# Per-slab token transpose moved from the tensor engine to a DRAM re-cut plus vector-engine 32×32 transposes, with earlier row gathers

A Trainium2 kernel in raw Bass, reviewed for correctness before it was run.

## The reference

~~~python
import numpy as np
import jax
import jax.numpy as jnp
def _softmax(x, axis=-1):
    return jax.nn.softmax(x, axis=axis)
def _gelu(x):
    return jax.nn.gelu(x, approximate=True)
def _silu(x):
    return jax.nn.silu(x)
def _sigmoid(x):
    return jax.nn.sigmoid(x)
def _layernorm(x, axis=-1, eps=1e-05):
    m = jnp.mean(x, axis=axis, keepdims=True)
    v = jnp.var(x, axis=axis, keepdims=True)
    return (x - m) / jnp.sqrt(v + eps)
def _scatter_add(tgt, idx, src, axis=0):
    return tgt.at[idx].add(src)
def _segment_sum(src, seg, n):
    return jax.ops.segment_sum(src, seg, n)
kernel_name = 'mk_adaln_ffn_d1_seqx_r2_fff9f0'
def setup_inputs(seed: int=0):
    np.random.seed(seed)
    _w = jnp.asarray
    def _rec_inputs():
        import jax
        import jax.numpy as jnp
        _rk = jax.random.key(seed)
        x = -0.0003929 + 0.9999 * jax.random.normal(jax.random.fold_in(_rk, 1), (4, 1024, 512), jnp.float32)
        _lenS = 1024 - jax.random.randint(jax.random.fold_in(_rk, 7), (4,), 0, max(1, 1024 // 4) + 1, jnp.int32)
        _lenS2 = 1024 - jax.random.randint(jax.random.fold_in(_rk, 8), (4,), 0, max(1, 1024 // 4) + 1, jnp.int32)
        cond_256 = -0.0209273 + 1.04763 * jax.random.normal(jax.random.fold_in(_rk, 11), (4, 128), jnp.float32)
        return (x, cond_256)
    x, cond_256 = _rec_inputs()
    def _L0_cond_setup():
        import jax, jax.numpy as jnp
        import numpy as np
        EPS = 1e-08
        def hamilton(q1, q2):
            w1, x1, y1, z1 = (q1[..., i, :] for i in range(4))
            w2, x2, y2, z2 = (q2[..., i, :] for i in range(4))
            w = w1 * w2 - x1 * x2 - y1 * y2 - z1 * z2
            x = w1 * x2 + x1 * w2 + y1 * z2 - z1 * y2
            y = w1 * y2 - x1 * z2 + y1 * w2 + z1 * x2
            z = w1 * z2 + x1 * y2 - y1 * x2 + z1 * w2
            return jnp.stack([w, x, y, z], axis=-2)
        def _normalize(q):
            return q / jnp.sqrt(jnp.sum(q * q, axis=0, keepdims=True) + EPS)
        key = jax.random.key(seed)
        k1, k2, k3, k4 = jax.random.split(key, 4)
        B, T, d_model = (4, 2048, 512)
        quat_dim = d_model // 4
        x = jax.random.normal(k1, (B, T, d_model), dtype=jnp.float32)
        q_left = jax.random.normal(k2, (4, quat_dim), dtype=jnp.float32)
        q_right = jax.random.normal(k3, (4, quat_dim), dtype=jnp.float32)
        spectral_gate = jax.random.uniform(k4, (1, 1, 1, quat_dim), dtype=jnp.float32)
        return {'x': x, 'q_left': q_left, 'q_right': q_right, 'spectral_gate': spectral_gate}
    _L0_cond_all = _L0_cond_setup()
    _L0_cond_in = {k: v for k, v in _L0_cond_all.items() if k in ('q_right', 'spectral_gate')}
    del _L0_cond_all
    def _L0_ffn_setup():
        import jax, jax.numpy as jnp
        import numpy as np
        E = 8
        K = 2
        D = 512
        H = 2048
        CAP_FACTOR = 1.0
        key = jax.random.key(seed)
        ks = jax.random.split(key, 5)
        x = jax.random.normal(ks[0], (4, 1024, D), jnp.float32)
        gate_w = jax.random.normal(ks[1], (E, D), jnp.float32) * 0.02
        fc1_w = jax.random.normal(ks[2], (E, H, D), jnp.float32) * 0.02
        fc1_b = jnp.zeros((E, 1, H), jnp.float32)
        fc2_w = jax.random.normal(ks[3], (E, H, D), jnp.float32) * 0.02
        fc2_b = jnp.zeros((E, 1, D), jnp.float32)
        return {'x': x, 'gate_w': gate_w, 'fc1_w': fc1_w, 'fc1_b': fc1_b, 'fc2_w': fc2_w, 'fc2_b': fc2_b}
    _L0_ffn_all = _L0_ffn_setup()
    _L0_ffn_in = {k: v for k, v in _L0_ffn_all.items() if k in ('gate_w', 'fc1_w', 'fc1_b', 'fc2_w', 'fc2_b')}
    del _L0_ffn_all
    return {'x': x, 'cond_256': cond_256, 'L0_cond_q_right': _L0_cond_in['q_right'], 'L0_cond_spectral_gate': _L0_cond_in['spectral_gate'], 'L0_ffn_gate_w': _L0_ffn_in['gate_w'], 'L0_ffn_fc1_w': _L0_ffn_in['fc1_w'], 'L0_ffn_fc1_b': _L0_ffn_in['fc1_b'], 'L0_ffn_fc2_w': _L0_ffn_in['fc2_w'], 'L0_ffn_fc2_b': _L0_ffn_in['fc2_b']}
def reference(x, cond_256, L0_cond_q_right, L0_cond_spectral_gate, L0_ffn_gate_w, L0_ffn_fc1_w, L0_ffn_fc1_b, L0_ffn_fc2_w, L0_ffn_fc2_b):
    import jax
    import jax.numpy as jnp
    def _L0_cond_ref(x, q_left, q_right, spectral_gate):
        import jax, jax.numpy as jnp
        import numpy as np
        EPS = 1e-08
        def hamilton(q1, q2):
            w1, x1, y1, z1 = (q1[..., i, :] for i in range(4))
            w2, x2, y2, z2 = (q2[..., i, :] for i in range(4))
            w = w1 * w2 - x1 * x2 - y1 * y2 - z1 * z2
            x = w1 * x2 + x1 * w2 + y1 * z2 - z1 * y2
            y = w1 * y2 - x1 * z2 + y1 * w2 + z1 * x2
            z = w1 * z2 + x1 * y2 - y1 * x2 + z1 * w2
            return jnp.stack([w, x, y, z], axis=-2)
        def _normalize(q):
            return q / jnp.sqrt(jnp.sum(q * q, axis=0, keepdims=True) + EPS)
        B, T, d_model = x.shape
        quat_dim = d_model // 4
        x_quat = x.reshape(B, T, 4, quat_dim)
        x_spectral = jnp.fft.fft(x_quat, axis=1)
        x_filtered = jnp.fft.ifft(x_spectral * spectral_gate, axis=1).real.astype(x.dtype)
        q_left_n = _normalize(q_left)
        q_right_n = _normalize(q_right)
        conj_sign = jnp.array([1.0, -1.0, -1.0, -1.0], dtype=x.dtype)[:, None]
        q_right_conj = q_right_n * conj_sign
        x_right = hamilton(x_filtered, q_right_conj)
        x_rotated = hamilton(q_left_n, x_right)
        return x_rotated.reshape(B, T, d_model)
    def _L0_ffn_ref(x, gate_w, fc1_w, fc1_b, fc2_w, fc2_b):
        import jax, jax.numpy as jnp
        import numpy as np
        E = 8
        K = 2
        D = 512
        H = 2048
        CAP_FACTOR = 1.0
        B, S, Dm = x.shape
        xf = x.reshape(-1, Dm)
        N = xf.shape[0]
        cap = int(K * CAP_FACTOR * ((N + E - 1) // E))
        logits = xf @ gate_w.T
        scores = jax.nn.softmax(logits, axis=-1)
        topv, topi = jax.lax.top_k(scores, K)
        gates = topv / jnp.sum(topv, axis=-1, keepdims=True)
        offset = jnp.zeros((E,), jnp.int32)
        locs = []
        for j in range(K):
            mask = jax.nn.one_hot(topi[:, j], E, dtype=jnp.int32)
            loc_in = jnp.cumsum(mask, axis=0) - 1 + offset[None, :]
            locs.append(jnp.take_along_axis(loc_in, topi[:, j:j + 1], axis=1)[:, 0])
            offset = offset + mask.sum(axis=0)
        loc = jnp.stack(locs, axis=1)
        valid = loc < cap
        flat_idx = jnp.where(valid, topi * cap + loc, 0)
        w = valid.astype(xf.dtype)
        disp = jnp.zeros((E * cap, Dm), xf.dtype)
        disp = disp.at[flat_idx.reshape(-1)].add((xf[:, None, :] * w[:, :, None]).reshape(-1, Dm))
        de = disp.reshape(E, cap, Dm)
        h = jax.nn.relu(jnp.einsum('ecd,ehd->ech', de, fc1_w) + fc1_b)
        eo = jnp.einsum('ech,ehd->ecd', h, fc2_w) + fc2_b
        gathered = eo.reshape(E * cap, Dm)[flat_idx]
        out = jnp.sum(gathered * (gates * w)[:, :, None], axis=1)
        return out.reshape(B, S, Dm)
    x = x + _L0_ffn_ref(_L0_cond_ref(x, cond_256, L0_cond_q_right, L0_cond_spectral_gate), L0_ffn_gate_w, L0_ffn_fc1_w, L0_ffn_fc1_b, L0_ffn_fc2_w, L0_ffn_fc2_b)
    return x
_drawn_inputs = setup_inputs
def setup_inputs(seed=0):
    import zlib
    import numpy as np
    out = dict(_drawn_inputs(seed))
    spreads = {'L0_ffn_fc1_b': (0.0, 0.1), 'L0_ffn_fc2_b': (0.0, 0.1)}
    factors = {}
    for name, (base, spread) in spreads.items():
        noise = np.random.default_rng([zlib.crc32(name.encode()), seed]).standard_normal(out[name].shape)
        drawn = base * np.exp(spread * noise) if base else spread * noise
        out[name] = jnp.asarray(drawn.astype(out[name].dtype))
    for name, factor in factors.items():
        out[name] = (out[name] * factor).astype(out[name].dtype)
    return out
~~~

## The kernel before

This version passed the check below.

Parts that the change does not touch are left out, as marked.

~~~python
from contextlib import ExitStack
import concourse.bass as bass
from concourse import mybir
F32 = mybir.dt.float32
F32R = mybir.dt.float32r
I32 = mybir.dt.int32
BF16 = mybir.dt.bfloat16
ACT = mybir.ActivationFunctionType
ALU = mybir.AluOpType
X = mybir.AxisListType.X
ds = bass.ds
P = 128
def program(nc, x, cond, q_right, spectral, gate_w, fc1_w, fc1_b, fc2_w, fc2_b, out):
    B, S, D = x.shape
    E, H, _ = fc1_w.shape
    TOKENS = B * S
    TOPK = 2
    CAP = TOPK * (TOKENS // E)
    Q = D // P
    TJ = TOKENS // P
    HT = H // P
    SLAB = 512
    SB = SLAB // P
    SLABS = CAP // SLAB
    BLOCKS = E * CAP // P
    NS = E * SLABS
    STEPS = SLABS * HT
    AHEAD = 2
    RAW = 2
    HALF = SLAB // 2
    ROT_AT = (4, 6, 9, 11)
    FINISH_AT = (8, 13)
    PRE_AT = (7, 10, 12, 14)
    XC = 4
    CHUNKS = TJ // XC
    XBUF = 4
    LAG = 3
    UNITS = CHUNKS * Q
    JH = TJ // 2
    FIRST = 3 * SLABS
    BLK = 32
    W1_DMAS = P // BLK
    SKIP = 2 * TOKENS
    x_rows = x.rearrange("b s d -> (b s) d")
    x_tiles = x_rows.rearrange("(p j) d -> p j d", j=TJ)
    out_rows = out.rearrange("b s d -> (b s) d")
    out_tiles = out_rows.rearrange("(p j) d -> p j d", j=TJ)
    w1_rows = fc1_w.rearrange("e h d -> (e h) d")
    w2_rows = fc2_w.rearrange("e h d -> (e h) d")
    b2_rows = fc2_b.rearrange("e a d -> (e a) d")
    gates_dram = nc.dram_tensor("gates_dram", [TOKENS * E, 1], F32, kind="Internal").ap()
    ctx = ExitStack()
    with ctx:
        def sb(name, shape, dt=F32, where=ctx):
            return where.enter_context(nc.sbuf_tensor(name, shape, dt))
        def sem(name):
            return ctx.enter_context(nc.semaphore(name))
        ident = sb("ident", [P, P])
        rot = sb("rot", [P, Q, Q])
        b1T = sb("b1T", [P, E * HT])
        gather_row = sb("gather_row", [P, BLOCKS], I32)
        scatter_row = sb("scatter_row", [P, BLOCKS], I32)
        gate_row = sb("gate_row", [P, BLOCKS], I32)
# ... lines 64 to 134 left out
        yT_hi = sb("yT_hi", [P, 2, Q, SLAB], F32R)
        yT_lo = sb("yT_lo", [P, 2, Q, SLAB], F32R)
        h_hi = sb("h_hi", [P, 2, SLAB], F32R)
        h_lo = sb("h_lo", [P, 2, SLAB], F32R)
        h_full = sb("h_full", [P, SLAB])
        x_blk = sb("x_blk", [P, 2, D])
        y_half = sb("y_half", [P, Q, HALF])
        y_half2 = sb("y_half2", [P, Q, HALF])
        rows = sb("rows", [P, SB, D])
        b2_bc = sb("b2_bc", [P, D])
        gate_now = sb("gate_now", [P, SB])
        gather_now = sb("gather_now", [P, 2, SB], I32)
        scatter_now = sb("scatter_now", [P, 2, SB], I32)
        gate_at_now = sb("gate_at_now", [P, 2, SB], I32)
        b1_next = sb("b1_next", [P, HT])
        b1_now = sb("b1_now", [P, HT])
        eo = ctx.enter_context(nc.psum_tensor("eo", [P, SB, D], F32))
        hp = ctx.enter_context(nc.psum_tensor("hp", [P, 2, SLAB], F32))
        wp = ctx.enter_context(nc.psum_tensor("wp", [P, Q, P], F32))
        xp = ctx.enter_context(nc.psum_tensor("xp", [P, 2, HALF], F32))
# ... lines 155 to 162 left out
        eo_half = eo[:, :, :].rearrange("p a (b n) -> p (a b) n", b=2)
        small_in, gw_in, b1_in = sem("small_in"), sem("gw_in"), sem("b1_in")
        x_in0 = [sem(f"x_in0_{q}") for q in range(Q)]
        x_in = [x_in0] + [[sem(f"x_in{c}")] for c in range(1, CHUNKS)]
        x0_in = [sem(f"x0_in{b}") for b in range(SB)]
        out_init = sem("out_init")
        w1_in = [sem(f"w1_in{c}") for c in range(RAW)]
        w2_in = [sem(f"w2_in{c}") for c in range(RAW)]
        consts_ready, pool_chain, now_ready = sem("consts_ready"), sem("pool_chain"), sem("now_ready")
        small_T, b1_T, b1_kept = sem("small_T"), sem("b1_T"), sem("b1_kept")
        squares_ready, norms_ready, grot_ready = sem("squares_ready"), sem("norms_ready"), sem("grot_ready")
        xT_ps, xT_hi_ready, xT_ready, xT_used = sem("xT_ps"), sem("xT_hi_ready"), sem("xT_ready"), sem("xT_used")
        logitsT_kept, logits_T = sem("logitsT_kept"), sem("logits_T")
        y0_begun, part_ready = sem("y0_begun"), sem("part_ready")
        shifted, exps_ready, counts_ready, ahead_ready = (
            sem("shifted"), sem("exps_ready"), sem("counts_ready"), sem("ahead_ready"))
        gates_ready, gates_stored = sem("gates_ready"), sem("gates_stored")
        hot_t_ready, hots_p_ready = sem("hot_t_ready"), sem("hots_p_ready")
        hots_ready, hots_used, slots_ready = sem("hots_ready"), sem("hots_used"), sem("slots_ready")
        tables_ready, signs_ready = sem("tables_ready"), sem("signs_ready")
        dve_chain = sem("dve_chain")
        w1_T, w1_hi_ready, w1_ready = sem("w1_T"), sem("w1_hi_ready"), sem("w1_ready")
        w2_hi_ready, w2_ready = sem("w2_hi_ready"), sem("w2_ready")
        blk_in = [sem(f"blk_in{c}") for c in range(2)]
        x_T, rotated, y_hi_ready, y_ready = sem("x_T"), sem("rotated"), sem("y_hi_ready"), sem("y_ready")
        fc1_done, fc2_done = sem("fc1_done"), sem("fc2_done")
        h_hi_ready, h_full_ready, h_ready = sem("h_hi_ready"), sem("h_full_ready"), sem("h_ready")
        rows_in, b2_in, rows_out = sem("rows_in"), sem("b2_in"), sem("rows_out")
        pre_done, sums_ready, b1_taken, b1_found = (
            sem("pre_done"), sem("sums_ready"), sem("b1_taken"), sem("b1_found"))
        def experts(eng, body):
            with eng.Fori(0, E - 1) as e:
                body(e, False)
            body(E - 1, True)
        block = ctx.enter_context(nc.Block())
        @block.sync
        def _(sp):
            sp.dma_start(small[0:Q, :], cond).then_inc(small_in, 16)
            sp.dma_start(small[Q:2 * Q, :], q_right).then_inc(small_in, 16)
            sp.dma_start(small[2 * Q:2 * Q + 1, :], spectral.rearrange("a b c d -> (a b c) d")).then_inc(small_in, 16)
            sp.dma_start(gw_nat[:, :], gate_w).then_inc(gw_in, 16)
            for q in range(Q):
                sp.dma_start(x_all[:, 0:XC, q * P:(q + 1) * P], x_tiles[:, 0:XC, q * P:(q + 1) * P]).then_inc(x_in0[q], 16)
            sp.dma_start(b1_nat[:, :], fc1_b.rearrange("e a (t p) -> (e a t) p", p=P)).then_inc(b1_in, 16)
            for c in range(1, CHUNKS):
                tiles = slice(XC * c, XC * (c + 1))
                sp.dma_start(x_all[:, tiles, :], x_tiles[:, tiles, :]).then_inc(x_in[c][0], 16)
            def load_w1(row, c):
                tile = w1_rows[ds(row, P), :].rearrange("(hq r) (k dq c) -> dq r k hq c", r=BLK, k=Q, c=BLK)
                for dq in range(P // BLK):
                    part = w1_raw[dq * BLK:(dq + 1) * BLK, c, :].rearrange("r (k hq c) -> r k hq c", k=Q, c=BLK)
                    sp.dma_start(part, tile[dq]).then_inc(w1_in[c], 16)
            for n in range(RAW):
                load_w1(n * P, n)
                sp.dma_start(w2_raw[:, n, :], w2_rows[n * P:(n + 1) * P, :]).then_inc(w2_in[n], 16)
            for c in range(CHUNKS):
                tiles = slice(XC * c, XC * (c + 1))
                for arrived in x_in[c]:
                    sp.wait_ge(arrived, 16)
                sp.dma_start(out_tiles[:, tiles, :], x_all[:, tiles, :]).then_inc(out_init, 16)
            with sp.Fori(1, E * HT // RAW) as m:
                for c in range(RAW):
                    sp.wait_ge(w1_T, RAW * m + (c - RAW + 1))
                    load_w1(m * (RAW * P) + c * P, c)
                    sp.wait_ge(w2_ready, RAW * m + (c - RAW + 1))
                    sp.dma_start(w2_raw[:, c, :], w2_rows[ds(m * (RAW * P) + c * P, P), :]).then_inc(w2_in[c], 16)
        @block.gpsimd
        def _(pool):
            chain = [0]
            def link(ins):
                chain[0] += 1
                ins.then_inc(pool_chain, 1)
                pool.wait_ge(pool_chain, chain[0])
            link(pool.memset(ident[:, :], 0.0))
            pool.affine_select(out=ident[:, :], in_=ident[:, :], compare_op=ALU.not_equal, fill=1.0, base=0,
                               pattern=[[-1, P]], channel_multiplier=1).then_inc(consts_ready, 1)
            link(pool.memset(sign[:, :, :, :], 1.0))
            NEGATIVE = (((0, 1), (0, 2), (0, 3), (1, 2), (2, 3), (3, 1)), ((1, 0), (1, 2), (2, 0), (2, 3), (3, 0), (3, 1)))
            for a in range(2):
                for i, j in NEGATIVE[a]:
                    ins = pool.memset(sign[:, a, i, j:j + 1], -1.0)
            ins.then_inc(signs_ready, 1)
            pool.iota(part_i[:, :], pattern=[[0, 1]], base=0, channel_multiplier=1)
            pool.iota(j1[:, :], pattern=[[1, TJ]], base=1, channel_multiplier=0, allow_small_or_imprecise_dtypes=True)
            pool.iota(first_i[:, :], pattern=[[-1, E]], base=E, channel_multiplier=0)
            pool.iota(expert_i[:, :], pattern=[[1, E], [0, BLOCKS // E]], base=0, channel_multiplier=0)
            pool.iota(base_i[:, :], pattern=[[CAP, E]], base=0, channel_multiplier=0).then_inc(consts_ready, 1)
            pool.iota(value[:, :, :], pattern=[[1, P], [0, TJ]], base=0, channel_multiplier=0,
                      allow_small_or_imprecise_dtypes=True)
# ... lines 252 to 254 left out
            pool.affine_select(out=before[:, :], in_=ones[:, :], compare_op=ALU.is_gt, fill=0.0, base=0,
                               pattern=[[1, P]], channel_multiplier=-1).then_inc(consts_ready, 1)
            pool.wait_ge(slots_ready, 1)
            for b in range(SB):
                pool.indirect_dma_start(
                    rows[:, b, :], None, x_rows,
                    bass.IndirectOffsetOnAxis(ap=gather_row[:, b:b + 1], axis=0)).then_inc(x0_in[b], 16)
            pool.wait_ge(gates_ready, 1)
            pool.dma_start(gates_dram.rearrange("(p j e) a -> p j (e a)", j=TJ, e=E), gm[:, :, :]).then_inc(gates_stored, 16)
            pool.wait_ge(tables_ready, 1)
            def take_rows(s, par):
                pool.tensor_copy(gather_now[:, par, :], gather_row[:, ds(SB * s, SB)]).then_inc(now_ready, 1)
                pool.tensor_copy(scatter_now[:, par, :], scatter_row[:, ds(SB * s, SB)]).then_inc(now_ready, 1)
                pool.tensor_copy(gate_at_now[:, par, :], gate_row[:, ds(SB * s, SB)]).then_inc(now_ready, 1)
                pool.wait_ge(now_ready, 3 * (s + 1))
                pool.nop(nofuse=True)
            def gather_x(s, par, u, first=False):
                if not first:
                    pool.wait_ge(x_T, 4 * s + 2 * u)
                    pool.nop(nofuse=True)
                for bb in range(2):
                    b = 2 * u + bb
                    pool.indirect_dma_start(
                        x_blk[:, bb, :], None, x_rows,
                        bass.IndirectOffsetOnAxis(ap=gather_now[:, par, b:b + 1], axis=0)).then_inc(blk_in[bb], 16)
            def gather_rows(par):
                for b in range(SB):
                    pool.indirect_dma_start(
                        rows[:, b, :], None, out_rows,
                        bass.IndirectOffsetOnAxis(ap=gather_now[:, par, b:b + 1], axis=0)).then_inc(rows_in, 16)
                    pool.indirect_dma_start(
                        gate_now[:, b:b + 1], None, gates_dram,
                        bass.IndirectOffsetOnAxis(ap=gate_at_now[:, par, b:b + 1], axis=0)).then_inc(rows_in, 16)
            take_rows(0, 0)
            take_rows(1, 1)
            gather_x(1, 1, 0, first=True)
            pool.dma_start(b2_bc[:, :], b2_rows[0:1, :].partition_broadcast(P)).then_inc(b2_in, 16)
            pool.wait_ge(gates_stored, 16)
            pool.wait_ge(out_init, 16 * CHUNKS)
            pool.wait_ge(x_T, SB)
            gather_rows(0)
            gather_x(1, 1, 1)
            def expert(e, last):
                for half in range(SLABS):
                    s = e * SLABS + half
                    end = last and half == SLABS - 1
                    for b in range(SB):
                        pool.wait_ge(sums_ready, SB * (s + 1) + b + 1)
                        pool.nop(nofuse=True)
                        pool.indirect_dma_start(
                            out_rows, bass.IndirectOffsetOnAxis(ap=scatter_now[:, half, b:b + 1], axis=0),
                            rows[:, b, :], None, bounds_check=TOKENS - 1, oob_is_err=False).then_inc(rows_out, 16)
                    pool.wait_ge(rows_out, (s + 1) * (16 * SB))
                    pool.nop(nofuse=True)
                    if not (last and half >= SLABS - 2):
                        take_rows(s + 2, half)
                        gather_x(s + 2, half, 0)
                    if not end:
                        if half == SLABS - 1:
                            pool.dma_start(b2_bc[:, :], b2_rows[ds(e + 1, 1), :].partition_broadcast(P)
                                           ).then_inc(b2_in, 16)
                        gather_rows((half + 1) % 2)
                    if not (last and half >= SLABS - 2):
                        gather_x(s + 2, half, 1)
            experts(pool, expert)
        @block.scalar
        def _(act):
# ... lines 322 to 337 left out
            act.activation(ex[:, :, :], dl[:, :, :], ACT.Exp).then_inc(exps_ready, 1)
            act.wait_ge(consts_ready, 2)
            act.wait_ge(part_ready, 1)
            for c in range(2 * TOPK):
# ... lines 342 to 352 left out
            def hidden(g, hh, first=0):
                c = hh % 2
                act.wait_ge(fc1_done, g + 1)
                if first == 0:
                    act.wait_ge(fc2_done, g * SB)
                act.activation(h_hi[:, c, :], hp[:, c, :], ACT.Relu, bias=b1_now[:, hh:hh + 1]).then_inc(h_hi_ready, 1)
                if first < 2:
                    act.wait_ge(h_ready, g + 1)
                act.activation(h_full[:, :], hp[:, c, :], ACT.Relu, bias=b1_now[:, hh:hh + 1]).then_inc(h_full_ready, 1)
            def split_y(s, par, u):
                act.wait_ge(rotated, 8 * s + 4 * u + (4 - 8 + FIRST))
                act.activation(yT_hi[:, par, :, u * HALF:(u + 1) * HALF], y_half[:, :, :], ACT.Copy
                               ).then_inc(y_hi_ready, 1)
            for n in range(AHEAD):
                make_tile(0, n, n, n)
            for u, y in enumerate((y_half, y_half2)):
                act.wait_ge(x_T, 2 * (u + 1))
                for i in range(Q):
                    act.activation(y[:, i, :], eo_half[:, 4 * u, :], ACT.Copy, scale=rot[:, i, 0:1]).then_inc(y0_begun, 1)
            for u, y in enumerate((y_half, y_half2)):
                act.wait_ge(rotated, 3 * (u + 1))
                act.activation(yT_hi[:, 0, :, u * HALF:(u + 1) * HALF], y[:, :, :], ACT.Copy).then_inc(y_hi_ready, 1)
            act.wait_ge(b1_kept, 1)
            act.activation(b1_now[:, :], b1T[:, 0:HT], ACT.Copy).then_inc(b1_taken, 1)
            act.wait_ge(b1_taken, 1)
            hidden(0, 0, first=2)
            def expert(e, last):
                for half in range(SLABS):
                    for hh in range(HT):
                        end = last and half == SLABS - 1
                        g = e * STEPS + half * HT + hh
                        if half == 0 and hh + AHEAD < HT:
                            make_tile(e, hh + AHEAD, e * HT + hh + AHEAD, hh % RAW)
                        if half == SLABS - 1 and hh + AHEAD >= HT and not last:
                            make_tile(e + 1, hh + AHEAD - HT, e * HT + hh + AHEAD, hh % RAW)
                        if not (end and hh == HT - 1):
                            if hh == HT - 1 and half == SLABS - 1:
                                act.wait_ge(b1_found, e + 1)
                                act.wait_ge(h_full_ready, g + 1)
                                act.activation(b1_now[:, :], b1_next[:, :], ACT.Copy).then_inc(b1_taken, 1)
                                act.wait_ge(b1_taken, e + 2)
                            hidden(g + 1, (hh + 1) % HT)
                        if half == SLABS - 1 and hh == HT // 2 and not last:
                            act.activation(b1_next[:, :], b1T[:, ds((e + 1) * HT, HT)], ACT.Copy).then_inc(b1_found, 1)
                        if hh in FINISH_AT and not end:
                            split_y(e * SLABS + half + 1, (half + 1) % 2, FINISH_AT.index(hh))
            experts(act, expert)
        @block.vector
        def _(dve):
            chain = [0]
            def link(ins):
                chain[0] += 1
                ins.then_inc(dve_chain, 1)
                dve.wait_ge(dve_chain, chain[0])
            dve.wait_ge(small_T, 1)
# ... lines 408 to 410 left out
            link(dve.tensor_reduce(nrm[:, 0:2], sq[:, :, :], X, ALU.add))
            dve.tensor_scalar(nrm[:, 0:2], nrm[:, 0:2], 1e-8, None, ALU.add).then_inc(squares_ready, 1)
            dve.wait_ge(norms_ready, 1)
            link(dve.reciprocal(nrm[:, 0:2], nrm[:, 2:4]))
# ... lines 415 to 417 left out
            MOVES = ((0, slice(0, 4), slice(0, 4)), (1, slice(0, 4, 2), slice(1, 4, 2)), (1, slice(1, 4, 2), slice(0, 4, 2)),
# ... lines 419 to 440 left out
            dve.tensor_copy(b1T[:, :], b1_ps).then_inc(b1_kept, 1)
            dve.wait_ge(consts_ready, 2)
            dve.tensor_copy(part_f[:, :], part_i[:, :]).then_inc(part_ready, 1)
            dve.tensor_copy(first_f[:, :], first_i[:, :]).then_inc(h_ready, 1)
            dve.tensor_copy(expert_f[:, :], expert_i[:, :])
            link(dve.tensor_copy(base_f[:, :], base_i[:, :]))
            for u in range(UNITS):
                dve.wait_ge(xT_hi_ready, u + 1)
                dve.tensor_tensor(xT_lo[:, u % XBUF, :], eo[:, u % Q, :], xT_hi[:, u % XBUF, :].bitcast(F32), ALU.subtract
                                  ).then_inc(xT_ready, 1)
            def per_e(ap):
                return ap.unsqueeze(2).to_broadcast([P, TJ, E])
            mx, sm, v1, v2, w1m, w2m, gs, g1, g2 = (st[:, k, :] for k in range(9))
# ... lines 454 to 464 left out
            for k, (v, w) in enumerate(((v1, w1m), (v2, w2m))):
# ... lines 466 to 471 left out
                if k == 0:
                    link(dve.scalar_tensor_tensor(score[:, :, :], hot_k, -2.0, score[:, :, :], ALU.mult, ALU.add))
            dve.wait_ge(consts_ready, 3)
            link(dve.tensor_tensor_scan(cnt[:, :, :].rearrange("p k j -> p (k j)"),
                                        carry[:, :, :].rearrange("p k j -> p (k j)"),
# ... lines 477 to 491 left out
            link(dve.tensor_scalar(b_i[:, :], slot_i[:, :], P - 1, None, ALU.bitwise_and))
            dve.tensor_copy(q_f[:, :, :].rearrange("p k j -> p (k j)"), q_i[:, :]).then_inc(sums_ready, SB)
            link(dve.tensor_copy(b_f[:, :, :].rearrange("p k j -> p (k j)"), b_i[:, :]))
            for c in range(2 * TOPK):
# ... lines 496 to 504 left out
                dve.tensor_tensor(hot_q[:, k, 0, :, js], hot_t[:, c % 2, :, :],
                                  j1[:, js].unsqueeze(1).to_broadcast([P, BLOCKS, JH]), ALU.mult).then_inc(hots_ready, 1)
            link(dve.tensor_tensor(gs, v1, v2, ALU.add))
            link(dve.reciprocal(gs, gs))
# ... lines 509 to 511 left out
            link(dve.tensor_tensor(wt[:, :, :], hot[:, 1, :, :].rearrange("p e j -> p j e"), per_e(g2), ALU.mult))
            dve.tensor_tensor(gm[:, :, :], gm[:, :, :], wt[:, :, :], ALU.add).then_inc(gates_ready, 1)
            dve.wait_ge(hots_used, 2 * TOPK)
            link(dve.tensor_copy(j_part[:, :], token_ps[:, 0, :]))
            link(dve.scalar_tensor_tensor(token1[:, :], token_ps[:, 1, :], float(TJ), j_part[:, :], ALU.mult, ALU.add))
            dve.tensor_scalar(gather_row[:, :], token1[:, :], -1.0, 0.0, ALU.add, ALU.max).then_inc(slots_ready, 1)
            dve.tensor_scalar(gate_f[:, :], token1[:, :], -1.0, 0.0, ALU.add, ALU.max)
            link(dve.tensor_scalar(skip[:, :], token1[:, :], 0.0, float(SKIP), ALU.is_equal, ALU.mult))
# ... lines 520 to 522 left out
            def turn_tile(e, hh, n, c):
                dve.wait_ge(w1_in[c], 16 * W1_DMAS * (e * (HT // RAW) + (hh // RAW + 1)))
                dve.wait_ge(w1_ready, n - 1)
                dve.transpose(w1_turned[:, c, :, :].rearrange("p q n -> p (q n)"), w1_raw[:, c, :]).then_inc(w1_T, 1)
            def make_tile(hh, n, c):
                dve.wait_ge(w1_hi_ready, n + 1)
# ... lines 529 to 531 left out
                dve.tensor_tensor(w2_lo[:, hh, :], w2_raw[:, c, :], w2_hi[:, hh, :].bitcast(F32), ALU.subtract
                                  ).then_inc(w2_ready, 1)
            def hidden_low(g, c):
                dve.wait_ge(h_full_ready, g + 1)
                dve.tensor_tensor(h_lo[:, c, :], h_full[:, :], h_hi[:, c, :].bitcast(F32), ALU.subtract
                                  ).then_inc(h_ready, 1)
            def rotate(s, k, jj):
                j = 2 * (k % 2) + jj
                if jj == 0:
                    dve.wait_ge(x_T, 4 * s + k + 1)
                for i in range(Q):
                    if j == 0:
                        if i == 0:
                            dve.wait_ge(y_ready, 2 * s + k // 2)
                        ins = dve.tensor_scalar(y_half[:, i, :], xp[:, jj, :], rot[:, i, j:j + 1], None, ALU.mult)
                    else:
                        if i == 0:
                            dve.wait_ge(rotated, 8 * s + 2 * k + (jj - 8 + FIRST))
                        ins = dve.scalar_tensor_tensor(y_half[:, i, :], xp[:, jj, :], rot[:, i, j:j + 1],
                                                       y_half[:, i, :], ALU.mult, ALU.add)
                ins.then_inc(rotated, 1)
            def split_y(s, par, u, y=y_half):
                dve.wait_ge(y_hi_ready, 2 * s + u + 1)
                dst = slice(u * HALF, (u + 1) * HALF)
                dve.tensor_tensor(yT_lo[:, par, :, dst], y[:, :, :], yT_hi[:, par, :, dst].bitcast(F32),
                                  ALU.subtract).then_inc(y_ready, 1)
            for n in range(AHEAD):
                dve.wait_ge(w1_in[n], 16 * W1_DMAS)
                dve.transpose(w1_turned[:, n, :, :].rearrange("p q n -> p (q n)"), w1_raw[:, n, :]).then_inc(w1_T, 1)
                make_tile(n, n, n)
            def add_component(u, y, j, n):
                if n:
                    dve.wait_ge(rotated, 3 * u + n)
                for i in range(Q):
                    if n == 0:
                        dve.wait_ge(y0_begun, Q * u + i + 1)
                    ins = dve.scalar_tensor_tensor(y[:, i, :], eo_half[:, 4 * u + j, :], rot[:, i, j:j + 1], y[:, i, :],
                                                   ALU.mult, ALU.add)
                ins.then_inc(rotated, 1)
            add_component(0, y_half, 2, 0)
            add_component(0, y_half, 3, 1)
            add_component(0, y_half, 1, 2)
            add_component(1, y_half2, 2, 0)
            split_y(0, 0, 0)
            add_component(1, y_half2, 3, 1)
            add_component(1, y_half2, 1, 2)
            split_y(0, 0, 1, y_half2)
            hidden_low(0, 0)
            def expert(e, last):
                for half in range(SLABS):
                    s = e * SLABS + half
                    end = last and half == SLABS - 1
                    for hh in range(HT):
                        g = e * STEPS + half * HT + hh
                        tile = e * HT + hh + AHEAD
                        if half == 0 and hh + AHEAD < HT:
                            turn_tile(e, hh + AHEAD, tile, hh % RAW)
                            make_tile(hh + AHEAD, tile, hh % RAW)
                        if half == SLABS - 1 and hh + AHEAD >= HT and not last:
                            turn_tile(e + 1, hh + AHEAD - HT, tile, hh % RAW)
                            make_tile(hh + AHEAD - HT, tile, hh % RAW)
                        if not end:
                            for k, at in enumerate(ROT_AT):
                                if hh in (at, at + 1):
                                    rotate(s + 1, k, hh - at)
                            if hh in FINISH_AT:
                                split_y(s + 1, (half + 1) % 2, FINISH_AT.index(hh))
                        if hh in PRE_AT:
                            b = PRE_AT.index(hh)
                            if b == 0:
                                dve.wait_ge(rows_in, (s + 1) * (32 * SB))
                                dve.wait_ge(b2_in, 16 * (e + 1))
                            dve.scalar_tensor_tensor(rows[:, b, :], b2_bc[:, :], gate_now[:, b:b + 1], rows[:, b, :],
                                                     ALU.mult, ALU.add).then_inc(pre_done, 1)
                        if not (end and hh == HT - 1):
                            hidden_low(g + 1, (hh + 1) % 2)
                        if hh == HT - 1:
                            for b in range(SB):
                                dve.wait_ge(fc2_done, (g + 1) * SB + b + 1)
                                dve.wait_ge(pre_done, SB * s + b + 1)
                                dve.scalar_tensor_tensor(rows[:, b, :], eo[:, b, :], gate_now[:, b:b + 1],
                                                         rows[:, b, :], ALU.mult, ALU.add).then_inc(sums_ready, 1)
            experts(dve, expert)
        @block.tensor
        def _(pe):
            pe.wait_ge(consts_ready, 1)
            pe.wait_ge(small_in, 48)
            pe.wait_ge(gw_in, 16)
            pe.transpose(small_ps, small[0:9, :], ident[0:9, 0:9]).then_inc(fc2_done, SB)
            for q in range(Q):
                ins = pe.transpose(gw_ps[:, q * E:(q + 1) * E], gw_nat[:, q * P:(q + 1) * P], ident[0:E, 0:E])
            ins.then_inc(small_T, 1)
            def take_logits(u):
                bank = hp[0:2 * E, (u // Q) % 2, :]
# ... lines 626 to 631 left out
            def turn_logits(g):
                pe.wait_ge(logitsT_kept, g + 1)
                for t in range(XC):
                    at = (g * XC + t) * 2 * E
                    ins = pe.transpose(xp_all[:, at:at + 2 * E], logitsT[:, g % 2, t * P:(t + 1) * P],
                                       ident[0:2 * E, 0:2 * E])
                ins.then_inc(logits_T, 1)
            for u in range(UNITS + LAG):
                if u < UNITS:
# ... lines 641 to 644 left out
                    for t in range(XC):
                        ins = pe.transpose(eo[:, u % Q, t * P:(t + 1) * P],
                                           x_all[:, (u // Q) * XC + t, (u % Q) * P:(u % Q + 1) * P], ident[:, :])
                    ins.then_inc(xT_ps, 1)
                if u == LAG - 1:
                    pe.wait_ge(b1_in, 16)
                    pe.wait_ge(grot_ready, 1)
                    pe.transpose(b1_ps, b1_nat[:, :], ident[:, :]).then_inc(b1_T, 1)
                if u >= LAG:
                    take_logits(u - LAG)
                if u % Q == 1 and u >= 2 * Q:
                    turn_logits(u // Q - 2)
            turn_logits(CHUNKS - 1)
            pe.wait_ge(consts_ready, 3)
            pe.wait_ge(counts_ready, 1)
            pe.matmul(ahead_ps, before[:, :], tot[:, :], start=True, stop=False)
            pe.matmul(ahead_ps[:, E:2 * E], ones[:, :], tot[:, 0:E], start=False, stop=True).then_inc(ahead_ready, 1)
            def transpose_x(s, k):
                if k % 2 == 0:
                    for bb in range(2):
                        pe.wait_ge(blk_in[bb], 32 * s + 16 * (k // 2) - 16)
                pe.wait_ge(rotated, 8 * s + 2 * k + (FIRST - 8))
                for jj in range(2):
                    for bb in range(2):
                        j = 2 * (k % 2) + jj
                        ins = pe.transpose(xp[:, jj, bb * P:(bb + 1) * P], x_blk[:, bb, j * P:(j + 1) * P], ident[:, :])
                ins.then_inc(x_T, 1)
            def fc1(g, tile, hh, par):
                pe.wait_ge(w1_ready, tile + 1)
                pe.wait_ge(h_ready, g)
                bank = hp[:, hh % 2, :]
                for q in range(Q):
                    pe.matmul(bank, w1T_hi[:, hh, q, :], yT_hi[:, par, q, :], start=(q == 0), stop=False)
                    pe.matmul(bank, w1T_hi[:, hh, q, :], yT_lo[:, par, q, :], start=False, stop=False)
                    ins = pe.matmul(bank, w1T_lo[:, hh, q, :], yT_hi[:, par, q, :], start=False, stop=(q == Q - 1))
                ins.then_inc(fc1_done, 1)
            def fc2(e, g, s, hh, c):
                pe.wait_ge(w2_ready, e * HT + hh + 1)
                pe.wait_ge(h_hi_ready, g + 1)
                for b in range(SB):
                    if hh == 0:
                        pe.wait_ge(sums_ready, SB * s + (b + 1))
                    blk = slice(b * P, (b + 1) * P)
                    pe.matmul(eo[:, b, :], h_hi[:, c, blk], w2_hi[:, hh, :], start=(hh == 0), stop=False)
# ... lines 689 to 694 left out
            for c in range(2 * TOPK):
                pe.wait_ge(hots_ready, c + 1)
                pe.wait_ge(hots_p_ready, c + 1)
                for j in range(c % 2 * JH, (c % 2 + 1) * JH):
                    ins = pe.matmul(token_ps, hot_b[:, c // 2, :, j], hot_q[:, c // 2, :, :, j],
                                    start=(c == 0 and j == 0), stop=(c == 2 * TOPK - 1 and j == TJ - 1))
                ins.then_inc(hots_used, 1)
            for b in range(SB):
                pe.wait_ge(x0_in[b], 16)
                for j in range(Q):
                    ins = pe.transpose(eo_half[:, 4 * (b // 2) + j, b % 2 * P:(b % 2 + 1) * P], rows[:, b, j * P:(j + 1) * P], ident[:, :])
                ins.then_inc(x_T, 1)
            pe.wait_ge(w1_ready, 1)
            for u in range(2):
                pe.wait_ge(y_ready, u + 1)
                cols = slice(u * HALF, (u + 1) * HALF)
                for q in range(Q):
                    pe.matmul(hp[:, 0, cols], w1T_hi[:, 0, q, :], yT_hi[:, 0, q, cols], start=(q == 0), stop=False)
                    pe.matmul(hp[:, 0, cols], w1T_hi[:, 0, q, :], yT_lo[:, 0, q, cols], start=False, stop=False)
                    ins = pe.matmul(hp[:, 0, cols], w1T_lo[:, 0, q, :], yT_hi[:, 0, q, cols], start=False, stop=(q == Q - 1))
            ins.then_inc(fc1_done, 1)
            def expert(e, last):
                for half in range(SLABS):
                    s = e * SLABS + half
                    end = last and half == SLABS - 1
                    for hh in range(HT):
                        g = e * STEPS + half * HT + hh
                        if hh in ROT_AT and not end:
                            transpose_x(s + 1, ROT_AT.index(hh))
                        if hh < HT - 1:
                            fc1(g + 1, e * HT + hh + 1, hh + 1, half)
                        elif not end:
                            pe.wait_ge(y_ready, 2 * (s + 2))
                            fc1(g + 1, e * HT + (HT if half == SLABS - 1 else 0), 0, (half + 1) % 2)
                        fc2(e, g, s, hh, hh % 2)
            experts(pe, expert)
_INS = ['x', 'cond_256', 'L0_cond_q_right', 'L0_cond_spectral_gate', 'L0_ffn_gate_w', 'L0_ffn_fc1_w',
        'L0_ffn_fc1_b', 'L0_ffn_fc2_w', 'L0_ffn_fc2_b']
def kernel(**inputs):
# ... lines 734 to 739 left out
    for name in _INS:
        a = _np.ascontiguousarray(inputs[name])
        arrays[f"in_{name}"] = a
        args.append(nc.dram_tensor(f"in_{name}", a.shape, _mybir.dt.from_np(a.dtype), kind="ExternalInput").ap())
    shape = tuple(inputs["x"].shape)
    args.append(nc.dram_tensor("out_0", shape, _mybir.dt.float32, kind="ExternalOutput").ap())
# ... lines 746 to 749 left out
~~~

## The change

The rewrite takes the tensor engine out of the per-slab transpose of gathered tokens, so that it runs only fc1 and fc2 in the expert loop. Each gathered pair of 128-row blocks is stored to a DRAM scratch by the scalar queue and read back cut into 32×32 blocks, as the fc1 weights already are. The vector engine's block transpose turns these into `x_turned`, and the quaternion rotation reads them from SBUF instead of PSUM. The index copy is split so that the token gather for slab s+2 can start before slab s's scatter, and `y_half2` now shares memory with `x_turned`.

~~~diff
--- before.py
+++ after.py
@@ -27,9 +27,12 @@
     STEPS = SLABS * HT
     AHEAD = 2
     RAW = 2
     HALF = SLAB // 2
-    ROT_AT = (4, 6, 9, 11)
+    STORE_AT = (1, 5)
+    CUT_AT = (2, 6)
+    TURN_AT = (3, 8)
+    ROT_AT = (4, 9)
     FINISH_AT = (8, 13)
     PRE_AT = (7, 10, 12, 14)
     XC = 4
     CHUNKS = TJ // XC
@@ -47,8 +50,9 @@
     out_tiles = out_rows.rearrange("(p j) d -> p j d", j=TJ)
     w1_rows = fc1_w.rearrange("e h d -> (e h) d")
     w2_rows = fc2_w.rearrange("e h d -> (e h) d")
     b2_rows = fc2_b.rearrange("e a d -> (e a) d")
+    slots_dram = nc.dram_tensor("slots_dram", [2, 2, P, D], F32, kind="Internal").ap()
     gates_dram = nc.dram_tensor("gates_dram", [TOKENS * E, 1], F32, kind="Internal").ap()
     ctx = ExitStack()
     with ctx:
         def sb(name, shape, dt=F32, where=ctx):
@@ -137,10 +141,11 @@
         h_hi = sb("h_hi", [P, 2, SLAB], F32R)
         h_lo = sb("h_lo", [P, 2, SLAB], F32R)
         h_full = sb("h_full", [P, SLAB])
         x_blk = sb("x_blk", [P, 2, D])
+        x_turned = sb("x_turned", [P, 2, Q, P])
         y_half = sb("y_half", [P, Q, HALF])
-        y_half2 = sb("y_half2", [P, Q, HALF])
+        y_half2 = x_turned[:, :, :, :].rearrange("p b q n -> p (b q n)").rearrange("p (q n) -> p q n", q=Q)
         rows = sb("rows", [P, SB, D])
         b2_bc = sb("b2_bc", [P, D])
         gate_now = sb("gate_now", [P, SB])
         gather_now = sb("gather_now", [P, 2, SB], I32)
@@ -167,9 +172,10 @@
         x0_in = [sem(f"x0_in{b}") for b in range(SB)]
         out_init = sem("out_init")
         w1_in = [sem(f"w1_in{c}") for c in range(RAW)]
         w2_in = [sem(f"w2_in{c}") for c in range(RAW)]
-        consts_ready, pool_chain, now_ready = sem("consts_ready"), sem("pool_chain"), sem("now_ready")
+        consts_ready, pool_chain = sem("consts_ready"), sem("pool_chain")
+        gather_taken, now_ready = sem("gather_taken"), sem("now_ready")
         small_T, b1_T, b1_kept = sem("small_T"), sem("b1_T"), sem("b1_kept")
         squares_ready, norms_ready, grot_ready = sem("squares_ready"), sem("norms_ready"), sem("grot_ready")
         xT_ps, xT_hi_ready, xT_ready, xT_used = sem("xT_ps"), sem("xT_hi_ready"), sem("xT_ready"), sem("xT_used")
         logitsT_kept, logits_T = sem("logitsT_kept"), sem("logits_T")
@@ -183,8 +189,9 @@
         dve_chain = sem("dve_chain")
         w1_T, w1_hi_ready, w1_ready = sem("w1_T"), sem("w1_hi_ready"), sem("w1_ready")
         w2_hi_ready, w2_ready = sem("w2_hi_ready"), sem("w2_ready")
         blk_in = [sem(f"blk_in{c}") for c in range(2)]
+        cut_out, cut_in, cut_T = sem("cut_out"), sem("cut_in"), sem("cut_T")
         x_T, rotated, y_hi_ready, y_ready = sem("x_T"), sem("rotated"), sem("y_hi_ready"), sem("y_ready")
         fc1_done, fc2_done = sem("fc1_done"), sem("fc2_done")
         h_hi_ready, h_full_ready, h_ready = sem("h_hi_ready"), sem("h_full_ready"), sem("h_ready")
         rows_in, b2_in, rows_out = sem("rows_in"), sem("b2_in"), sem("rows_out")
@@ -193,8 +200,13 @@
         def experts(eng, body):
             with eng.Fori(0, E - 1) as e:
                 body(e, False)
             body(E - 1, True)
+        def load_cut(eng, to, rows_128, arrived):
+            cut = rows_128.rearrange("(hq r) (k dq c) -> dq r k hq c", r=BLK, k=Q, c=BLK)
+            for dq in range(W1_DMAS):
+                part = to[dq * BLK:(dq + 1) * BLK, :].rearrange("r (k hq c) -> r k hq c", k=Q, c=BLK)
+                eng.dma_start(part, cut[dq]).then_inc(arrived, 16)
         block = ctx.enter_context(nc.Block())
         @block.sync
         def _(sp):
             sp.dma_start(small[0:Q, :], cond).then_inc(small_in, 16)
@@ -207,12 +219,9 @@
             for c in range(1, CHUNKS):
                 tiles = slice(XC * c, XC * (c + 1))
                 sp.dma_start(x_all[:, tiles, :], x_tiles[:, tiles, :]).then_inc(x_in[c][0], 16)
             def load_w1(row, c):
-                tile = w1_rows[ds(row, P), :].rearrange("(hq r) (k dq c) -> dq r k hq c", r=BLK, k=Q, c=BLK)
-                for dq in range(P // BLK):
-                    part = w1_raw[dq * BLK:(dq + 1) * BLK, c, :].rearrange("r (k hq c) -> r k hq c", k=Q, c=BLK)
-                    sp.dma_start(part, tile[dq]).then_inc(w1_in[c], 16)
+                load_cut(sp, w1_raw[:, c, :], w1_rows[ds(row, P), :], w1_in[c])
             for n in range(RAW):
                 load_w1(n * P, n)
                 sp.dma_start(w2_raw[:, n, :], w2_rows[n * P:(n + 1) * P, :]).then_inc(w2_in[n], 16)
             for c in range(CHUNKS):
@@ -261,17 +270,20 @@
                     bass.IndirectOffsetOnAxis(ap=gather_row[:, b:b + 1], axis=0)).then_inc(x0_in[b], 16)
             pool.wait_ge(gates_ready, 1)
             pool.dma_start(gates_dram.rearrange("(p j e) a -> p j (e a)", j=TJ, e=E), gm[:, :, :]).then_inc(gates_stored, 16)
             pool.wait_ge(tables_ready, 1)
-            def take_rows(s, par):
-                pool.tensor_copy(gather_now[:, par, :], gather_row[:, ds(SB * s, SB)]).then_inc(now_ready, 1)
+            def take_gather(s, par):
+                pool.tensor_copy(gather_now[:, par, :], gather_row[:, ds(SB * s, SB)]).then_inc(gather_taken, 1)
+                pool.wait_ge(gather_taken, s + 1)
+                pool.nop(nofuse=True)
+            def take_scatter(s, par):
                 pool.tensor_copy(scatter_now[:, par, :], scatter_row[:, ds(SB * s, SB)]).then_inc(now_ready, 1)
                 pool.tensor_copy(gate_at_now[:, par, :], gate_row[:, ds(SB * s, SB)]).then_inc(now_ready, 1)
-                pool.wait_ge(now_ready, 3 * (s + 1))
+                pool.wait_ge(now_ready, 2 * (s + 1))
                 pool.nop(nofuse=True)
             def gather_x(s, par, u, first=False):
                 if not first:
-                    pool.wait_ge(x_T, 4 * s + 2 * u)
+                    pool.wait_ge(cut_T, 2 * (2 * s + u - 1))
                     pool.nop(nofuse=True)
                 for bb in range(2):
                     b = 2 * u + bb
                     pool.indirect_dma_start(
@@ -284,10 +296,11 @@
                         bass.IndirectOffsetOnAxis(ap=gather_now[:, par, b:b + 1], axis=0)).then_inc(rows_in, 16)
                     pool.indirect_dma_start(
                         gate_now[:, b:b + 1], None, gates_dram,
                         bass.IndirectOffsetOnAxis(ap=gate_at_now[:, par, b:b + 1], axis=0)).then_inc(rows_in, 16)
-            take_rows(0, 0)
-            take_rows(1, 1)
+            for s in range(2):
+                take_gather(s, s)
+                take_scatter(s, s)
             gather_x(1, 1, 0, first=True)
             pool.dma_start(b2_bc[:, :], b2_rows[0:1, :].partition_broadcast(P)).then_inc(b2_in, 16)
             pool.wait_ge(gates_stored, 16)
             pool.wait_ge(out_init, 16 * CHUNKS)
@@ -297,8 +310,11 @@
             def expert(e, last):
                 for half in range(SLABS):
                     s = e * SLABS + half
                     end = last and half == SLABS - 1
+                    if not (last and half >= SLABS - 2):
+                        take_gather(s + 2, half)
+                        gather_x(s + 2, half, 0)
                     for b in range(SB):
                         pool.wait_ge(sums_ready, SB * (s + 1) + b + 1)
                         pool.nop(nofuse=True)
                         pool.indirect_dma_start(
@@ -306,10 +322,9 @@
                             rows[:, b, :], None, bounds_check=TOKENS - 1, oob_is_err=False).then_inc(rows_out, 16)
                     pool.wait_ge(rows_out, (s + 1) * (16 * SB))
                     pool.nop(nofuse=True)
                     if not (last and half >= SLABS - 2):
-                        take_rows(s + 2, half)
-                        gather_x(s + 2, half, 0)
+                        take_scatter(s + 2, half)
                     if not end:
                         if half == SLABS - 1:
                             pool.dma_start(b2_bc[:, :], b2_rows[ds(e + 1, 1), :].partition_broadcast(P)
                                            ).then_inc(b2_in, 16)
@@ -393,10 +408,22 @@
                                 act.wait_ge(b1_taken, e + 2)
                             hidden(g + 1, (hh + 1) % HT)
                         if half == SLABS - 1 and hh == HT // 2 and not last:
                             act.activation(b1_next[:, :], b1T[:, ds((e + 1) * HT, HT)], ACT.Copy).then_inc(b1_found, 1)
-                        if hh in FINISH_AT and not end:
-                            split_y(e * SLABS + half + 1, (half + 1) % 2, FINISH_AT.index(hh))
+                        if not end:
+                            s1 = e * SLABS + half + 1
+                            if hh in STORE_AT:
+                                u = STORE_AT.index(hh)
+                                for bb in range(2):
+                                    act.wait_ge(blk_in[bb], 16 * (2 * s1 + u - 1))
+                                act.dma_start(slots_dram[u].rearrange("b p d -> p b d"), x_blk[:, :, :]).then_inc(cut_out, 16)
+                            if hh in CUT_AT:
+                                u = CUT_AT.index(hh)
+                                act.wait_ge(cut_out, 16 * (2 * s1 + u - 1))
+                                for bb in range(2):
+                                    load_cut(act, x_blk[:, bb, :], slots_dram[u, bb], cut_in)
+                            if hh in FINISH_AT:
+                                split_y(s1, (half + 1) % 2, FINISH_AT.index(hh))
             experts(act, expert)
         @block.vector
         def _(dve):
             chain = [0]
@@ -534,22 +561,26 @@
             def hidden_low(g, c):
                 dve.wait_ge(h_full_ready, g + 1)
                 dve.tensor_tensor(h_lo[:, c, :], h_full[:, :], h_hi[:, c, :].bitcast(F32), ALU.subtract
                                   ).then_inc(h_ready, 1)
-            def rotate(s, k, jj):
-                j = 2 * (k % 2) + jj
-                if jj == 0:
-                    dve.wait_ge(x_T, 4 * s + k + 1)
+            def turn_x(s, u):
+                dve.wait_ge(cut_in, 2 * W1_DMAS * 16 * (2 * s + u - 1))
+                dve.wait_ge(rotated, 8 * s + 4 * u + (FIRST - 8))
+                for bb in range(2):
+                    dve.transpose(x_turned[:, bb, :, :].rearrange("p q n -> p (q n)"), x_blk[:, bb, :]
+                                  ).then_inc(cut_T, 1)
+            def rotate(s, u, j):
+                if j == 0:
+                    dve.wait_ge(cut_T, 2 * (2 * s + u))
+                    dve.wait_ge(y_ready, 2 * s + u)
+                else:
+                    dve.wait_ge(rotated, 8 * s + 4 * u + (j - 8 + FIRST))
                 for i in range(Q):
+                    y = y_half[:, i, :].rearrange("p (b n) -> p b n", b=2)
                     if j == 0:
-                        if i == 0:
-                            dve.wait_ge(y_ready, 2 * s + k // 2)
-                        ins = dve.tensor_scalar(y_half[:, i, :], xp[:, jj, :], rot[:, i, j:j + 1], None, ALU.mult)
+                        ins = dve.tensor_scalar(y, x_turned[:, :, j, :], rot[:, i, j:j + 1], None, ALU.mult)
                     else:
-                        if i == 0:
-                            dve.wait_ge(rotated, 8 * s + 2 * k + (jj - 8 + FIRST))
-                        ins = dve.scalar_tensor_tensor(y_half[:, i, :], xp[:, jj, :], rot[:, i, j:j + 1],
-                                                       y_half[:, i, :], ALU.mult, ALU.add)
+                        ins = dve.scalar_tensor_tensor(y, x_turned[:, :, j, :], rot[:, i, j:j + 1], y, ALU.mult, ALU.add)
                 ins.then_inc(rotated, 1)
             def split_y(s, par, u, y=y_half):
                 dve.wait_ge(y_hi_ready, 2 * s + u + 1)
                 dst = slice(u * HALF, (u + 1) * HALF)
@@ -567,8 +598,9 @@
                         dve.wait_ge(y0_begun, Q * u + i + 1)
                     ins = dve.scalar_tensor_tensor(y[:, i, :], eo_half[:, 4 * u + j, :], rot[:, i, j:j + 1], y[:, i, :],
                                                    ALU.mult, ALU.add)
                 ins.then_inc(rotated, 1)
+            dve.nop().then_inc(cut_T, 2)
             add_component(0, y_half, 2, 0)
             add_component(0, y_half, 3, 1)
             add_component(0, y_half, 1, 2)
             add_component(1, y_half2, 2, 0)
@@ -590,13 +622,17 @@
                         if half == SLABS - 1 and hh + AHEAD >= HT and not last:
                             turn_tile(e + 1, hh + AHEAD - HT, tile, hh % RAW)
                             make_tile(hh + AHEAD - HT, tile, hh % RAW)
                         if not end:
-                            for k, at in enumerate(ROT_AT):
-                                if hh in (at, at + 1):
-                                    rotate(s + 1, k, hh - at)
-                            if hh in FINISH_AT:
-                                split_y(s + 1, (half + 1) % 2, FINISH_AT.index(hh))
+                            for u in range(2):
+                                if hh == TURN_AT[u] and u == 0:
+                                    turn_x(s + 1, u)
+                                if ROT_AT[u] <= hh < ROT_AT[u] + Q:
+                                    rotate(s + 1, u, hh - ROT_AT[u])
+                                if hh == FINISH_AT[u]:
+                                    split_y(s + 1, (half + 1) % 2, u)
+                                if hh == TURN_AT[u] and u == 1:
+                                    turn_x(s + 1, u)
                         if hh in PRE_AT:
                             b = PRE_AT.index(hh)
                             if b == 0:
                                 dve.wait_ge(rows_in, (s + 1) * (32 * SB))
@@ -658,18 +694,8 @@
             pe.wait_ge(consts_ready, 3)
             pe.wait_ge(counts_ready, 1)
             pe.matmul(ahead_ps, before[:, :], tot[:, :], start=True, stop=False)
             pe.matmul(ahead_ps[:, E:2 * E], ones[:, :], tot[:, 0:E], start=False, stop=True).then_inc(ahead_ready, 1)
-            def transpose_x(s, k):
-                if k % 2 == 0:
-                    for bb in range(2):
-                        pe.wait_ge(blk_in[bb], 32 * s + 16 * (k // 2) - 16)
-                pe.wait_ge(rotated, 8 * s + 2 * k + (FIRST - 8))
-                for jj in range(2):
-                    for bb in range(2):
-                        j = 2 * (k % 2) + jj
-                        ins = pe.transpose(xp[:, jj, bb * P:(bb + 1) * P], x_blk[:, bb, j * P:(j + 1) * P], ident[:, :])
-                ins.then_inc(x_T, 1)
             def fc1(g, tile, hh, par):
                 pe.wait_ge(w1_ready, tile + 1)
                 pe.wait_ge(h_ready, g)
                 bank = hp[:, hh % 2, :]
@@ -718,10 +744,8 @@
                     s = e * SLABS + half
                     end = last and half == SLABS - 1
                     for hh in range(HT):
                         g = e * STEPS + half * HT + hh
-                        if hh in ROT_AT and not end:
-                            transpose_x(s + 1, ROT_AT.index(hh))
                         if hh < HT - 1:
                             fc1(g + 1, e * HT + hh + 1, hh + 1, half)
                         elif not end:
                             pe.wait_ge(y_ready, 2 * (s + 2))
~~~

## The check

The check is the build for the chip, then a run in the instruction-level simulator with its race detector on. The run must end, and the outputs must be finite and agree with the reference within bounds. The ways it can end:

A. it passes
B. a data race: two accesses to the same memory (SBUF, PSUM or DRAM) that nothing orders, a PSUM bank conflict among them
C. a semaphore race: a wait that different increments can meet, or an increment or clear that is not ordered with a wait and can change what the wait sees
D. deadlock or hang: instructions wait on each other for ever, whether the build finds the cycle, the simulator stops, or the run times out
E. NaN or inf turns up in an output or on the way
F. wrong values: finite, but they differ from the reference by more than the check allows
G. a read of memory that was never written or still holds another tile's data, or an access out of bounds
H. the build refuses the kernel: no space, an operand or instruction that the hardware rules do not allow, or a check of the builder such as low-precision accumulation
I. the chip stops the program with an error

## The review, before the run

Constants: Q=4, SB=4, SLABS=2, HT=16, W1_DMAS=4, FIRST=6. Slabs s=1..15 have two units u each; unit (s,u) has ordinal n=2s+u-1.

**Layout, safe.** `load_cut` puts x[32hq+r, 128k+32dq+c] at partition 32dq+r, column 128k+32hq+c. The block transpose moves it to partition 32dq+c, column 128k+32hq+r. So `x_turned[d, bb, k, n]` is token n, feature 128k+d. The `(b n)` view of `y_half` matches it.

**Counts, safe.**
- `blk_in[bb]` gets 16 per unit and ACT waits 16n.
- `cut_out` gets 16 per unit and ACT waits 16n.
- `cut_in` gets 8 DMAs × 16 = 128 per unit and DVE waits 128n.
- `cut_T` is 2 from the `nop` plus 2 per unit. It reaches 2(2s+u) after unit (s,u), as `rotate` expects. `gather_x` waits 2(2s+u-1), the preceding unit.
- `rotated` starts at 6 and gains 8 per slab, so the `turn_x` and `rotate` formulas agree.
- `x_T` stops at 4, and its remaining waits need no more.
- `gather_taken` (s+1) and `now_ready` (2(s+1)) match their copies.

**x_blk and slots_dram, safe.** The chain is gather, `blk_in`, store, `cut_out`, reload, `cut_in`, transpose, `cut_T`, next gather. It also orders the next store into `slots_dram[u]` after the old reloads.

**x_turned and y_half2, safe.** The first `turn_x` waits `rotated` ≥ 6. ACT's read of `y_half2` is covered by `y_hi_ready`. DVE's own `split_y` read is covered by `y_ready` → PE → `fc1_done` → ACT → `h_full_ready`, which DVE waits on in `hidden_low(0, 0)`. Both tensors are 4 KiB per partition, so space does not change.

**yT reuse without the PE transposes, safe.** ACT passes `fc1_done` in `hidden(g + 1)` before it writes the other parity of `yT_hi`. DVE follows through `y_hi_ready`.

**Deadlock, none found.** In slab s, ACT stores at hh=1 and cuts at 2, and DVE turns at 3. Pool then gathers u=1 for ACT's store at hh=5, and DVE turns that at 8. Pool's early gather for s+2 waits only on that hh=8 turn. `gather_rows` for slab s is issued before both of these Pool gathers. The last expert's guards stop at slab 15.

**gather_now, the least trusted place.** At the top of Pool's iteration s, `take_gather(s + 2, half)` overwrites `gather_now[:, half, :]`. That same half supplies the offsets of `gather_rows(half)` for slab s, issued at the end of iteration s-1. Those DMAs report on `rows_in`, which Pool never waits on. DVE waits on it only at hh=7 (`PRE_AT[0]`) of slab s.

Pool's last wait before the overwrite is in `gather_x(s + 1, ..., 1)`. It needs `turn_x(s + 1, 0)`, which DVE issues at hh=3, before its `rows_in` wait.

For s=0: `gather_rows(0)` issues four row gathers that read `gather_now[:, 0, b]`. Pool then waits `cut_T` ≥ 4, and `take_gather(2, 0)` writes the same words. No chain connects those DMAs' completion to this copy.

The old `take_rows` ran after `rows_out`, which follows `sums_ready` and hence DVE's `rows_in` wait. That order is gone for `gather_now`, while `gate_at_now` keeps it. The hh=8 `cut_T` wait would restore the order, but it sits inside `gather_x`, after the copy.

Pool program order would suffice only if the offset read counts as finished at issue. The kernel elsewhere waits even for same-engine reuse, for example `h_full_ready` before rewriting `b1_now`. In practice the offsets are probably read long before the overwrite, so wrong values are unlikely; a race report is the likely outcome.

**Build and numerics.** The DMA shapes, block transpose and 3-D vector operands resemble forms already in use. `slots_dram` is fully written before it is read. The arithmetic order is unchanged.

A 0.38, B 0.50, C 0.03, D 0.03, E 0.005, F 0.02, G 0.01, H 0.02, I 0.005

Forecast: B.

## The result

The version failed with a data race.

~~~text
RaceCondition: Single-core race (core 0)
WRITE(gather_now) without proper synchronization with prior op READ(gather_now) that updates rows_in to 16, but this WRITE only waited on rows_in >= 0.
Prior Instruction I-233 :  PL DMACopy out=[dt.float32@rows_set:[[2048, 128], [1, 512]]] in=[dt.float32@out_0_set:[[512, 4096], [1, 512]], dt.int32@gather_now_set:[[8, 128], [1, 1]], R[Pool_last_index_231]] queue=qPoolDynamic mode=Copy oob_is_err=True cce_op=AluOpType.bypass single_packet=False ant_dge_precooked=False  update:S[rows_in]+=16
Current Instruction I-268 :  PL TensorCopy out=[dt.int32@gather_now_set:[[8, 128], [1, 4]]] in=[dt.int32@gather_row_set:R[Pool_tmp_277][[64, 128], [1, 4]]]  update:S[gather_taken]++1
~~~

## The repair

A later version passed the same check. Against the failing version:

~~~diff
--- before.py
+++ after.py
@@ -306,18 +306,20 @@
             pool.wait_ge(out_init, 16 * CHUNKS)
             pool.wait_ge(x_T, SB)
             gather_rows(0)
             gather_x(1, 1, 1)
             def expert(e, last):
                 for half in range(SLABS):
                     s = e * SLABS + half
                     end = last and half == SLABS - 1
                     if not (last and half >= SLABS - 2):
+                        pool.wait_ge(rows_in, (s + 1) * (32 * SB))
+                        pool.nop(nofuse=True)
                         take_gather(s + 2, half)
                         gather_x(s + 2, half, 0)
                     for b in range(SB):
                         pool.wait_ge(sums_ready, SB * (s + 1) + b + 1)
                         pool.nop(nofuse=True)
                         pool.indirect_dma_start(
                             out_rows, bass.IndirectOffsetOnAxis(ap=scatter_now[:, half, b:b + 1], axis=0),
                             rows[:, b, :], None, bounds_check=TOKENS - 1, oob_is_err=False).then_inc(rows_out, 16)
                     pool.wait_ge(rows_out, (s + 1) * (16 * SB))
~~~

## Why

**The fault.** `gather_now[:, half, :]` has two kinds of DMA reader. `gather_x` uses it for offsets into `x_rows` and `gather_rows` uses it for offsets into `out_rows`. The change brought the rewrite of that half forward and kept order only with the first kind.

In the old code `take_rows(s + 2, half)` stood after `pool.wait_ge(rows_out, (s + 1) * (16 * SB))`. Those scatters are issued after waits on `sums_ready`. DVE raises `sums_ready` for slab s only after `dve.wait_ge(rows_in, (s + 1) * (32 * SB))` at hh=7. So the old copy followed the completion of every row gather of slab s.

The new `take_gather(s + 2, half)` stands at the top of the iteration, before the `sums_ready` and `rows_out` waits.

**How the message arises.** `gather_rows` issues eight DMAs, each adding 16 to `rows_in`. The tool's prior read "updates rows_in to 16", so it is the first of them. That is the b=0 row gather of the `gather_rows(0)` that stands before the loop.

Pool then goes through `gather_x(1, 1, 1)`, which waits `cut_T` ≥ 2·(2+1−1) = 4. The start value 2 plus the two transposes of `turn_x(1, 0)` satisfies it. DVE issues those at hh=3 and first waits on `rows_in` at hh=7, so this wait says nothing about `rows_in`.

The reported write takes its source from `gather_row` at a register offset, so it is the copy in the loop body. On the first trip with half=0 it is `take_gather(2, 0)`, writing four words per partition that include the word the gather used. Hence "this WRITE only waited on rows_in >= 0".

The next `cut_T` wait, in `gather_x(s + 2, half, 0)`, needs the hh=8 transpose and would have implied the order. It comes after the copy.

The other reader is covered. At iteration s ≥ 1 the last `cut_T` wait includes unit (s, 1), whose transpose follows `blk_in` of the last `gather_x` on that half. `gate_at_now` and `scatter_now` are still rewritten by `take_scatter` after the `rows_out` wait.

**The repair.** The line that matters is `pool.wait_ge(rows_in, (s + 1) * (32 * SB))`, placed before `take_gather`. Eight DMAs of 16 make 128 per slab, and 32·SB is 128. At iteration s exactly s+1 calls of `gather_rows` have been issued, so the threshold is the full count and requires all four row gathers to have completed.

It adds no cycle, because Pool waits only for DMAs it issued earlier in its own code. This is a cure: the copy now really follows its readers. The price is that the index copy cannot start until slab s's row and gate gathers have landed, which is still ahead of the scatters.

The `pool.nop(nofuse=True)` repeats the kernel's habit after a Pool wait in the expert loop. No run shows whether the repair would pass without it. The repair contains nothing else.

**Not settled.** The message names one pair. That the b=1 to 3 gathers and later trips raced in the same way follows from the code, not from a report.

## On a chip

Possibly: an offset overwritten before its descriptor is built would fetch an `out` row belonging to slab s+2, and the sums would go wrong without an error. The Trainium skill's page "GPSIMD Engine Reference" says consecutive Pool instructions are not a barrier between the Q7 cores and that a pair of them generates the descriptors, so program order alone is no guarantee. Nothing shown says when the offset words are read, or how much time the `cut_T` wait in between leaves them, so harm on a chip is not established.

## The review in hindsight

The review was right in letter and in cause. The deciding step was to name `gather_rows` as a reader of `gather_now` and ask which semaphore its DMAs report on: "Those DMAs report on `rows_in`, which Pool never waits on." It then placed Pool's last wait in the DVE order, hh=3 against the `rows_in` wait at hh=7, and found no chain for s=0. That is the trip the tool reported.

It also explained why the old place was safe, why `gate_at_now` stayed safe, and why the hh=8 wait came too late. The repair adds the wait that this argument calls for.

One weakness is that it left 0.38 on a pass, in case an offset read counts as finished at issue. No printed line of the kernel supported that case. In the old loop `take_rows` came only after the row gathers had been waited for through `rows_in`, `sums_ready` and `rows_out`, and the review's own example of same-engine waits pointed the same way.

## What to carry to other kernels

When an index copy is moved earlier to prefetch, list every DMA that takes offsets from that buffer and find, for each, a wait on its completion before the new place of the copy. A wait that covers one reader, here `cut_T` for the token gathers, need not cover another that reports on a different semaphore. Treat the offset operand of an indirect DMA as a read that lasts until the DMA's full semaphore increment has arrived, even if the same engine issued the DMA and does the overwrite. When several DMAs share a semaphore, wait for the full sum of all those issued on it so far.
